# A change to a kernel

A Trainium2 kernel in raw Bass. Each change is traced through the code before it is run; then its result is given, and at the end why.

## The inputs

From the reference program:

~~~python
kernel_name = 'mk_gps_d1_gnn_r16_6e3821'
~~~

The reference program's inputs, by name, type and shape:

~~~text
x: float32 [6250, 256]
src: int32 [106250]
dst: int32 [106250]
edge_attr_64: float32 [106250, 64]
L0_gnn_W: float32 [320, 256]
L0_gnn_b: float32 [256]
L0_gnn_gamma: float32 [256]
L0_gnn_beta: float32 [256]
L0_mix_Wqkv: float32 [1536, 256]
L0_mix_Wout: float32 [256, 512]
L0_mix_bout: float32 [256]
L0_ffn_router_w: float32 [32, 256]
L0_ffn_router_b: float32 [32]
L0_ffn_W1: float32 [32, 256, 64]
L0_ffn_b1: float32 [32, 64]
L0_ffn_W2: float32 [32, 64, 256]
L0_ffn_b2: float32 [32, 256]
~~~

## The kernel

This version passes the check below. Parts that the changes do not touch are left out, as marked.

~~~python
from contextlib import ExitStack
import numpy as np
import concourse.bass as bass
from concourse import mybir
ALU = mybir.AluOpType
ACT = mybir.ActivationFunctionType
AX = mybir.AxisListType
F32 = mybir.dt.float32
F32R = mybir.dt.float32r
I32 = mybir.dt.int32
P = 128
N_NODES = 6250
D = 256
# ... lines 14 to 16 left out
NT = -(-N_NODES // P)
X_LOADS = [(0, 2), (2, 7)] + [(t, t + 7) for t in range(7, NT, 7)]
assert X_LOADS[-1][1] == NT
STORE = 4
STORES = -(-NT // STORE)
Y_PARTS = 5
WINDOW = 32
GROUPS = P // WINDOW
QUADS = 3
PAIR = GROUPS // 2
TILES = GROUPS * QUADS
GROUP_EDGES = QUADS * P
SUPER_EDGES = GROUPS * GROUP_EDGES
NS = 2 * -(-N_EDGES // (2 * SUPER_EDGES))
NI = NS // 2
LAST_GROUPS = -(-(N_EDGES - (NS - 1) * SUPER_EDGES) // GROUP_EDGES)
assert 0 < LAST_GROUPS <= GROUPS
NC = NS * QUADS
RING_CHUNKS = 10
RAW_CHUNKS = 5
RAW = RAW_CHUNKS * GROUPS
RAW_GROUP = 4
# ... lines 39 to 44 stand in the diff
SS_LATER = (3, 6)
CB = 3
CN = NT // CB
C_LAST = NT - CB * (CN - 1)
# ... lines 49 to 66 left out
def program(nc, x, attr, src, dst, base_group, base_row, w_gnn, b_gnn, gamma, beta, wq, wk_t, wv_t,
            wout_t, bout, router_t, router_b, experts, out):
    with ExitStack() as ctx:
        def sb(name, shape, dt=F32):
            return ctx.enter_context(nc.sbuf_tensor(name, shape, dt))
        def sem(name):
            return ctx.enter_context(nc.semaphore(name))
# ... lines 74 to 80 left out
        banks = ctx.enter_context(nc.psum_tensor("banks", [P, 8, 512], F32))
        acc = sb("acc", [P, NT + 1, D])
        ident = sb("ident", [P, P])
        iota = sb("iota", [P, D])
        eps = sb("eps", [P, 2])
# ... lines 86 to 92 left out
        src_i = sb("src_i", [P, NS * TILES], I32)
# ... lines 94 to 137 left out
        XT_PARTS = [(0, 5), (5, 7), (7, 9), (9, 11), (11, STORES)]
# ... lines 139 to 141 left out
        def wait_xt_stored(engine, m):
            lo, hi = XT_PARTS[xt_part(m)]
            engine.wait_ge(xt_stored[xt_part(m)], 16 * (hi - lo))
# ... lines 145 to 154 left out
        measured = sem("measured")
        averaged = sem("averaged")
        rooted = sem("rooted")
        inverted = sem("inverted")
        turned = sem("turned")
        xt_made = sem("xt_made")
        y_summed = sem("y_summed")
        y_made = sem("y_made")
# ... lines 163 to 167 left out
        node_work = sb("node_work", [P, 4 * C_LAST, D])
        class Buffers:
# ... lines 170 to 172 left out
            stats = sb("c_stats", [P, C_LAST, 6])
            moments = sb("c_moments", [P, C_LAST, 2])
            rstd = sb("c_rstd", [P, C_LAST])
# ... lines 176 to 183 left out
            bias = sb("bias", [P, D])
# ... lines 185 to 188 left out
            after = sb("after", [EXPERTS, 1])
# ... lines 190 to 213 left out
        class Semaphores:
# ... lines 215 to 222 left out
            rooted = sem("nodes_rooted")
            inverted = sem("nodes_inverted")
# ... lines 225 to 247 left out
        S = Semaphores()
# ... lines 249 to 256 left out
        AT_ONCE = 8
# ... lines 258 to 281 left out
        def load_packs(sp):
            for e in range(0, EXPERTS, AT_ONCE):
                some = slice(e, e + AT_ONCE)
                sp.dma_start(packs[0:HID, some, :], experts[some, 0:HID, 0:PICK].rearrange("e p n -> p e n")).then_inc(packs_landed, 16)
                sp.dma_start(packs[HID:P, some, 0:KC * HID],
                             experts[some, HID:P, 0:KC * HID].rearrange("e p n -> p e n")).then_inc(packs_landed, 16)
                sp.dma_start(packs[HID:P, some, KC * HID:PICK],
                             experts[some, 0:HID, KC * HID:PICK].rearrange("e p n -> p e n")).then_inc(packs_landed, 16)
# ... lines 290 to 298 left out
        def c_load(sp, n, k, m=CB):
# ... lines 300 to 303 left out
        def c_load_rows(sp, n, k, m=CB):
            if later(k):
                sp.wait_ge(S.rows_added, k)
            sp.dma_start(c_buf.x_rows[:, 0:m, :], x_tiles[:, bass.ds(n * CB, m), :]).then_inc(S.rows_landed, 16)
        def c_mix(pe, n, k, tiles, m=CB):
# ... lines 309 to 311 left out
            for j in tiles:
                out_j = flat(region(j, m))
# ... lines 314 to 361 left out
        def c_copy(act, k, part, m=CB):
# ... lines 363 to 365 left out
            if m == C_LAST:
                tiles = slice(part * 2, part * 2 + 2)
                act.copy(c_buf.xf_t[:, tiles, :], banks[:, tiles, 0:D]).then_inc(S.copied, 1)
            elif part == 0:
                act.copy(c_buf.xf_t[:, 0:2, :], banks[:, 6, :].rearrange("p (j d) -> p j d", d=D)).then_inc(S.copied, 1)
            else:
                act.copy(c_buf.xf_t[:, 2:3, :], turned_region(2, m)).then_inc(S.copied, 1)
        def c_rows(n, m=CB):
            return node_rows[:, bass.ds(n * CB, m), :]
        def c_moments(dve, n, k, which, m=CB):
# ... lines 376 to 389 left out
        def c_root(act, k, which, m=CB):
            act.wait_ge(S.aggregated, k * 2 + which + 1)
            act.activation(c_buf.rstd[:, 0:m], c_buf.moments[:, 0:m, 1], ACT.Sqrt,
                           bias=eps[:, 1 - which:2 - which]).then_inc(S.rooted, 1)
        def c_invert(dve, k, which, m=CB):
            dve.wait_ge(S.rooted, k * 2 + which + 1)
            dve.reciprocal(c_buf.rstd[:, 0:m], c_buf.rstd[:, 0:m]).then_inc(S.inverted, 1)
            dve.wait_ge(S.inverted, k * 2 + which + 1)
# ... lines 398 to 404 left out
        def c_rows_bias(dve, k, m=CB):
            dve.wait_ge(S.rows_landed, k * 16 + 16)
            dve.tensor_tensor(c_buf.x_rows[:, 0:m, :], c_buf.x_rows[:, 0:m, :], c_buf.bias[:, None, :].to_broadcast([P, m, D]),
                              ALU.add).then_inc(S.rows_biased, 1)
# ... lines 409 to 434 left out
        def c_choose(dve, n, k, m=CB):
# ... lines 436 to 454 left out
            dve.tensor_reduce(c_buf.batch_count[:, :], chosen.rearrange("p j e -> p e j"), AX.X, ALU.add).then_inc(S.batch_counted, 1)
# ... lines 456 to 467 left out
        def c_ranks(dve, n, k, m=CB):
# ... lines 469 to 472 left out
            dve.tensor_tensor(c_buf.counted[:, :], c_buf.counted[:, :], c_buf.batch_count[:, :], ALU.add).then_inc(S.batch_added, 1)
# ... lines 474 to 497 left out
        def c_slots(dve, n, k, m=CB):
# ... lines 499 to 504 left out
            dve.tensor_scalar(c_buf.offsets[:, :, :], offsets_region.rearrange("p (c e) -> p c e", c=3), float(P), None, ALU.mult).then_inc(S.offsets_read, 1)
# ... lines 506 to 511 left out
            dve.tensor_tensor(work, work, onehot[:, bass.ds(n * CB, m), :], ALU.mult).then_inc(S.slot_steps, 1)
            dve.wait_ge(S.slot_steps, k * 5 + 5)
            dve.tensor_reduce(c_buf.slot_f[:, 0:m], work, AX.X, ALU.add).then_inc(S.slots_made, 1)
            dve.wait_ge(S.slots_made, k * 2 + 1)
            dve.tensor_copy(slot_i[:, bass.ds(n * CB, m)], c_buf.slot_f[:, 0:m]).then_inc(S.slots_made, 1)
        CLEARS = 4
        def c_clear(dve, done):
# ... lines 519 to 521 left out
            dve.tensor_scalar(c_buf.counted[:, :], reversed_iota[:, :], 0.0, None, ALU.mult).then_inc(done, 1)
# ... lines 523 to 548 left out
        with ExitStack() as ctx_b:
            def sb_b(name, shape, dt=F32):
                return ctx_b.enter_context(nc.sbuf_tensor(name, shape, dt))
            w_edge = sb_b("w_edge", [P, D])
# ... lines 553 to 559 stand in the diff
            mask = sb_b("mask", [P, 2, TILES, WINDOW])
            place_mask = sb_b("place_mask", [P, 2, 2 * P])
            window = sb_b("window", [P, 2, D])
            w_node = place_mask
            b_rows = window[:, 0, :]
            mask_space = mask.rearrange("p h t w -> p (h t w)")
            stats = mask_space[:, 0:A_TILES * 6].rearrange("p (t f) -> p t f", f=6)
# ... lines 567 to 572 stand in the diff
            def average_at(i):
                lo, hi = A_LOADS[i]
                return max(lo - 2, stats_at(i, hi - 1))
            def root_after(i):
                return A_LOADS[i][0]
            def scale_at(i):
                return A_LOADS[i][0]
            XT_FIRST, XT_EARLY = 5, 5
            CLEAR_AT = NT + 8
# ... lines 582 to 592 stand in the diff
            kv_scale = sb_b("kv_scale", [P, HEADS])
            wkv_mean = sb_b("wkv_mean", [P, KC * 2 * HEADS])
            b_steps = sem("b_steps")
# ... lines 596 to 598 left out
            gathered = [sem(f"gathered{c}") for c in range(RING_CHUNKS)]
            edge_summed = sem("edge_summed")
            msg_added = sem("msg_added")
            silu_done = sem("silu_done")
            segments_summed = sem("segments_summed")
# ... lines 604 to 610 left out
            kv_copied = sem("kv_copied")
# ... lines 612 to 639 left out
            HALF = RING // 2
# ... lines 641 to 685 left out
            def run_sync(sp, begin, end, done=0):
                def load(i, part, first=False):
                    if not first:
                        sp.wait_ge(result_made, (i + done) * HALF + (part + 1) * LOAD // 2 - HALF)
                    sp.dma_start(slot_rows[:, part * LOAD:(part + 1) * LOAD, :],
                                 slot_tiles[:, bass.ds(i * RING + part * LOAD, LOAD), :]).then_inc(rows_landed[part], 16)
# ... lines 692 to 707 left out
            def run_tensor(pe, begin, end, done=0):
                def turn(i, q, first=False):
                    pe.wait_ge(slots_normed, (i + done) * HALF + q + 1)
                    if not (first and q < 2):
                        pe.wait_ge(slots_t_made, (i + done) * HALF + q - 1)
                    for a in range(2):
                        for k in range(KC):
                            cols = slice(k * P, (k + 1) * P)
                            ins = pe.transpose(banks[:, q % 2, a * D + k * P:a * D + (k + 1) * P], slot_xf[:, q % 2, a, cols], ident[:, :])
                    ins.then_inc(slots_turned, 1)
# ... lines 718 to 756 left out
            def run_scalar(act, begin, end, done=0):
# ... lines 758 to 764 left out
                def copy_turned(i, q, first=False):
                    act.wait_ge(slots_turned, (i + done) * HALF + q + 1)
                    if not (first and q < 2):
                        act.wait_ge(hidden_summed, (i + done) * HALF + q - 1)
                    act.copy(slot_xt[:, q % 2, :, :], banks[:, q % 2, :].rearrange("p (a d) -> p a d", a=2)).then_inc(slots_t_made, 1)
                def relu_hidden(i, q, first=False):
# ... lines 771 to 773 left out
                    act.activation(hidden_t[:, q % 2, :], banks[:, 2 + q % 2, 0:P], ACT.Relu,
                                   bias=b1_pairs[:, bass.ds(i * HALF + q, 1)]).then_inc(hidden_t_made, 1)
# ... lines 776 to 795 left out
            def run_vector(dve, begin, end, done=0):
                def norm_slots(i, q, first=False):
# ... lines 798 to 808 left out
                    dve.tensor_scalar(chosen_rows[:, q % PICKED, :], ones[:, :], chosen_pairs[:, bass.ds(i * HALF + q, 1)], None,
                                      ALU.mult).then_inc(chosen_spread, 1)
                def add_result(i, q, first=False):
# ... lines 812 to 818 left out
                    dve.scalar_tensor_tensor(out=result[:, r:r + 2, :], in0=banks[:, b:b + 2, 0:D], scalar=0.0, in1=slot_rows[:, c:c + 2, 0:D],
                                             op0=ALU.max, op1=ALU.add).then_inc(result_made, 1)
# ... lines 821 to 834 left out
            def begin_sync(sp, again):
                if not again:
                    sp.wait_ge(segments_summed, NC)
# ... lines 838 to 853 left out
            def begin_scalar(act, again):
                act.wait_ge(b1_summed, again + 1)
                act.copy(b1_pairs[:, :], banks[:, 0, 0:SLOT_TILES // 2]).then_inc(b1_made, 1)
                act.wait_ge(packs_landed, 16 * PACK_LOADS * (again + 1))
                act.wait_ge(experts_known, 2 * (again + 1))
                if not again:
                    act.wait_ge(segments_summed, NC)
                    act.wait_ge(S.logits_summed, CN)
                act.wait_ge(b1_made, again + 1)
            def begin_vector(dve, again):
# ... lines 864 to 871 left out
                dve.scalar_tensor_tensor(out=more_f[:, :], in0=banks[:, 1, P:P + 1], scalar=float(MAIN * RING), in1=c_buf.clean[:, :],
                                         op0=ALU.is_gt, op1=ALU.mult).then_inc(experts_known, 1)
# ... lines 874 to 886 left out
                if not again:
                    dve.wait_ge(S.turned, 2 * CN)
                    dve.wait_ge(segments_summed, NC)
            with nc.Block(no_gpsimd_drain=True) as block:
                @block.sync
                def _(sp):
# ... lines 893 to 906 left out
                    def store_xt(m):
                        lo, hi = m * STORE, min(m * STORE + STORE, NT)
                        sp.wait_ge(xt_made, hi)
                        sp.dma_start(xt_tiles[:, lo:hi, :], acc[:, lo:hi, :]).then_inc(xt_stored[xt_part(m)], 16)
                    def store_y(m):
                        lo, hi = m * STORE, min(m * STORE + STORE, NT)
                        sp.wait_ge(y_made, hi)
                        sp.dma_start(y_tiles[:, lo:hi, :], y[:, lo % Y_RING:lo % Y_RING + hi - lo, :]).then_inc(y_stored[m % Y_PARTS], 16)
                    sp.dma_start(w_node[:, :, :], w_gnn[0:D, :].rearrange("(k p) n -> p k n", p=P)).then_inc(first_landed, 16)
                    sp.dma_start(b_rows[:, :], b_gnn.to_broadcast([P, D])).then_inc(first_landed, 16)
# ... lines 917 to 924 left out
                    sp.wait_ge(measured, NT)
# ... lines 926 to 942 left out
                    for n in range(NC):
# ... lines 944 to 947 left out
                            load_kv((n - KV_AT) // 2 + 2)
                        if n == 0:
                            sp.wait_ge(zeroed, 2)
# ... lines 951 to 956 stand in the diff
                        b = batch_at(n, 2)
                        if b is not None:
                            c_load(sp, b + 1, b + 1, CB if b + 1 < CN - 1 else C_LAST)
# ... lines 960 to 967 left out
                def _(pool):
                    def gather(n):
                        c = n % RING_CHUNKS
                        if n >= RING_CHUNKS:
                            pool.wait_ge(segments_summed, n + 1 - RING_CHUNKS)
                        for g in range(gathers_of(n)):
                            pool.indirect_dma_start(
                                msg[:, c, g, :], None, y_dram,
                                bass.IndirectOffsetOnAxis(ap=src_i[:, n * GROUPS + g:n * GROUPS + g + 1], axis=0)).then_inc(gathered[c], 16)
                    def gather_raw(r):
# ... lines 978 to 983 stand in the diff
                            pool.wait_ge(x_landed[i % 2], 16 * (i // 2))
                        pool.dma_start(x_all[:, lo:hi, :], x_tiles[:, lo:hi, :]).then_inc(x_landed[i % 2], 16)
                    load_x(0)
                    load_x(1)
                    pool.memset(ident[:, :], 0.0).then_inc(pool_consts, 1)
                    pool.memset(tri[:, :], 1.0).then_inc(pool_consts, 1)
                    pool.memset(ones[:, :], 1.0).then_inc(consts_made, 1)
                    pool.memset(eps[:, 0:1], LN_EPS).then_inc(consts_made, 1)
                    pool.memset(eps[:, 1:2], GNN_EPS).then_inc(consts_made, 1)
                    pool.wait_ge(pool_consts, 2)
                    pool.affine_select(out=ident[:, :], in_=ident[:, :], compare_op=ALU.not_equal, fill=1.0, base=0,
# ... lines 995 to 1006 left out
                    pool.dma_start(src_i[:, :], src).then_inc(src_landed, 16)
# ... lines 1008 to 1010 left out
                    pool.dma_start(base_i[:, :], base_group.to_broadcast([P, NS * GROUPS])).then_inc(edges_landed, 16)
                    for g in range(GROUPS):
                        pool.dma_start(base_row_i[g * WINDOW:(g + 1) * WINDOW, :],
                                       base_row[g:g + 1, :].to_broadcast([WINDOW, NS])).then_inc(edges_landed, 16)
# ... lines 1015 to 1020 stand in the diff
                        gather(n)
                    pool.wait_ge(slots_emptied, 16 * EMPTIES)
                    for t in range(NT):
# ... lines 1024 to 1028 left out
                def _(pe):
                    def edge_products(n):
                        s, k = divmod(n, QUADS)
# ... lines 1032 to 1035 left out
                        for g in range(PAIR):
                            for a in range(2):
                                rows = slice(a * D_EDGE, (a + 1) * D_EDGE)
# ... lines 1039 to 1041 left out
                    def segment_sums(n):
# ... lines 1043 to 1051 left out
                        ins.then_inc(segments_summed, 1)
# ... lines 1053 to 1059 left out
                    def keys_values(u):
# ... lines 1061 to 1065 left out
                        if u >= 2:
                            pe.wait_ge(kv_copied, u - 1)
# ... lines 1068 to 1071 left out
                    def dots(t):
                        pe.wait_ge(v_scaled, t + 1)
                        for h in range(HEADS):
                            lanes = slice(h % 2 * DH, (h % 2 + 1) * DH)
                            head = slice(h * DH, (h + 1) * DH)
# ... lines 1077 to 1093 left out
                    def turn(j):
                        for i, (lo, hi) in enumerate(X_LOADS):
                            if j == lo:
                                pe.wait_ge(x_landed[i % 2], 16 * (i // 2 + 1))
# ... lines 1098 to 1114 stand in the diff
                    for _ in range(WARM_UP):
                        pe.matmul(banks[:, 6, 0:P], ident[:, :], ident[:, :], start=True, stop=True)
                    pe.wait_ge(first_landed, 16 * 2)
                    pe.wait_ge(consts_made, 7)
                    for k in range(KC):
                        ins = pe.matmul(banks[:, 7, 0:D], ones[:, :], w_node[:, k, :], start=(k == 0), stop=(k == KC - 1))
                    ins.then_inc(w_summed, 1)
                    turn(0)
                    pe.wait_ge(w_centred, 1)
                    for j in range(A_TILES):
                        if j + 1 < A_TILES:
                            turn(j + 1)
                        multiply(j)
                    pe.wait_ge(w_edge_landed, 32)
                    pe.wait_ge(xt_made, A_TILES)
                    edge_products(0)
                    for n in range(NC):
# ... lines 1132 to 1138 left out
                        if n == 0:
                            pe.wait_ge(y_made, A_TILES)
# ... lines 1141 to 1145 left out
                            ins.then_inc(wkv_summed, 1)
                        u = n - KV_AT
                        if 0 <= u < KV_UNITS:
# ... lines 1149 to 1154 stand in the diff
                            mix_weights()
                        if n == FIND_MISSED + STEPS:
                            pe.wait_ge(c_ready, 1)
# ... lines 1158 to 1226 left out
                    run_tensor(pe, 0, MAIN)
                @block.vector
                def _(dve):
# ... lines 1230 to 1236 stand in the diff
                    def make_mask(s):
                        if s >= 2:
                            dve.wait_ge(segments_summed, (s - 1) * QUADS)
# ... lines 1240 to 1246 left out
                    def add_blocks(s):
# ... lines 1248 to 1253 left out
                        both = acc[:, bass.ds(block, 2), :]
                        dve.tensor_tensor(both, both, banks[:, 4 + s % 2, :].rearrange("p (b d) -> p b d", b=2), ALU.add).then_inc(acc_added, 1)
                    def head_variances(t):
# ... lines 1257 to 1259 left out
                        dve.tensor_reduce(head_var[:, :], squares.rearrange("p (g d) -> p g d", d=DH), AX.X, ALU.add).then_inc(var_summed, 1)
                    def scale_values(t):
                        dve.wait_ge(heads_rooted, t + 1)
                        dve.reciprocal(head_var[:, :], head_var[:, :]).then_inc(heads_inverted, 1)
# ... lines 1264 to 1266 left out
                        dve.tensor_tensor(kv_scale[:, :], head_var[:, 0:HEADS], head_var[:, HEADS:2 * HEADS], ALU.mult).then_inc(scale_made, 1)
# ... lines 1268 to 1271 left out
                        dve.tensor_tensor(scaled_v[:, r, :].rearrange("p (g d) -> p g d", d=DH), kv[:, r, 0:INNER].rearrange("p (g d) -> p g d", d=DH),
                                          kv_scale[:, :, None].to_broadcast([P, HEADS, DH]), ALU.mult).then_inc(v_scaled, 1)
# ... lines 1274 to 1300 left out
                    def find_missed(c):
# ... lines 1302 to 1308 left out
                        if c in (1, 2, 3):
                            values, bound, op = ((work, float(2 * P), ALU.is_lt), (rel[:, :, :], 0.0, ALU.is_ge),
                                                 (rel[:, :, :], float(WINDOW), ALU.is_lt))[c - 1]
                            link(dve.scalar_tensor_tensor(out=missed[:, :, :], in0=values, scalar=bound, in1=missed[:, :, :],
                                                          op0=op, op1=ALU.mult))
                        if c == 3:
                            link(dve.tensor_scalar(missed[:, :, :], missed[:, :, :], -1.0, 1.0, ALU.mult, ALU.add))
                        if c == 4:
                            link(dve.scalar_tensor_tensor(out=missed[:, :, :], in0=dst_s, scalar=float(PAD_DST), in1=missed[:, :, :],
                                                          op0=ALU.is_lt, op1=ALU.mult))
                            link(dve.tensor_reduce(miss_sum[:, 0:1], missed[:, :, :].rearrange("p s t -> p (s t)"), AX.X, ALU.add))
                        if c == 5:
                            slope = float(P * CB // 2)
                            link(dve.tensor_scalar(block_f[:, :], iota[:, 0:NS], slope, slope * (1 - 2 * C_FIRST), ALU.mult, ALU.add))
                            link(dve.tensor_scalar(block_f[:, :], block_f[:, :], float(P * CB * (NI - 1 - C_FIRST)), None, ALU.min))
                            link(dve.tensor_tensor(work, dst_s, block_f[:, :, None].to_broadcast(wide), ALU.is_lt))
                            link(dve.tensor_reduce(miss_sum[:, 1:2], work.rearrange("p s t -> p (s t)"), AX.X, ALU.add))
                            link(dve.tensor_tensor(miss_sum[:, 0:1], miss_sum[:, 0:1], miss_sum[:, 1:2], ALU.add))
# ... lines 1327 to 1329 left out
                    def stats_of(t):
                        for i, (lo, hi) in enumerate(X_LOADS):
                            if t == lo:
                                dve.wait_ge(x_landed[i % 2], 16 * (i // 2 + 1))
# ... lines 1334 to 1361 stand in the diff
                    for i in range(2):
                        for t in range(*X_LOADS[i]):
                            stats_of(t)
                        average(i)
                    def prepare(c):
# ... lines 1367 to 1370 left out
                        if c == 1:
                            dve.wait_ge(edges_landed, 16 * (2 + GROUPS))
                            dve.wait_ge(turned, NT)
                            link(dve.tensor_copy(base_f[:, :, :], base_i.rearrange("p (s g) -> p s g", g=GROUPS)))
                        if c == 2:
                            link(dve.tensor_tensor(rel.rearrange("p s (k g) -> p s k g", g=GROUPS), dst_i.rearrange("p (s k g) -> p s k g", k=QUADS, g=GROUPS),
                                                   base_f[:, :, None, :].to_broadcast([P, NS, QUADS, GROUPS]), ALU.subtract))
                        if c == 3:
                            link(dve.tensor_scalar(block_i[:, :], base_i.rearrange("p (s g) -> p s g", g=GROUPS)[:, :, 0], 7, None,
# ... lines 1380 to 1384 left out
                        if c == 5:
                            link(dve.tensor_scalar(block_f[:, :], block_f[:, :], float(P), None, ALU.mult))
                            link(dve.tensor_copy(c_buf.row_node[:, :], base_row_i[:, :]))
                        if c in (6, 7):
                            for g in range((c - 6) * 2, (c - 6) * 2 + 2):
                                lanes = slice(g * WINDOW, (g + 1) * WINDOW)
                                ins = dve.tensor_scalar(c_buf.row_node[lanes, :], c_buf.row_node[lanes, :], row[lanes, :], float(-g * WINDOW), ALU.add, ALU.add)
                            link(ins)
# ... lines 1393 to 1398 stand in the diff
                    for j in range(A_TILES + 1):
                        for i, (lo, hi) in enumerate(A_LOADS):
                            for t in range(lo, hi):
                                if i >= 2 and j == stats_at(i, t):
                                    stats_of(t)
                            if i >= 2 and j == average_at(i):
                                average(i)
                            if j == scale_at(i):
                                invert_roots(i)
                        if j >= 1:
                            scale_and_bias(j - 1)
                        if j >= NT + 1:
                            prepare(j - NT - 1)
                    def centre_weights(c):
                        k, part = divmod(c, 2)
                        w_heads = wkv[:, k, :].rearrange("p (h d) -> p h d", d=DH)
                        mean = wkv_mean[:, k * 2 * HEADS:(k + 1) * 2 * HEADS]
                        if part == 0:
                            dve.wait_ge(wkv_summed, 1)
                            w_k = wkv[:, k, :].rearrange("p (b n) -> p b n", b=2)
                            link(dve.scalar_tensor_tensor(out=w_k, in0=banks[:, 2:4, :], scalar=-1.0 / D, in1=w_k, op0=ALU.mult, op1=ALU.add))
                            link(dve.tensor_reduce(mean, w_heads, AX.X, ALU.add))
                        else:
                            link(dve.tensor_scalar(mean, mean, 1.0 / DH, None, ALU.mult))
                            dve.tensor_tensor(w_heads, w_heads, mean[:, :, None].to_broadcast([P, 2 * HEADS, DH]), ALU.subtract).then_inc(centred_weights, 1)
                    def centre_queries():
                        mean = wkv_mean[:, 0:PAIRS]
                        dve.wait_ge(consts_landed, 16 * N_CONSTS)
                        link(dve.tensor_reduce(mean, wq_sb[:, :, :], AX.X, ALU.add))
                        link(dve.tensor_scalar(mean, mean, 1.0 / D, None, ALU.mult))
                        dve.tensor_tensor(wq_sb[:, :, :], wq_sb[:, :, :], mean[:, :, None].to_broadcast([P, PAIRS, D]),
# ... lines 1430 to 1436 stand in the diff
                        s = supertile_at(n, 2)
                        if s is not None:
                            make_place(s)
# ... lines 1440 to 1524 left out
                def _(act):
                    def silu(n):
                        c = n % RING_CHUNKS
                        act.wait_ge(msg_added, n + 1)
                        act.activation(msg[:, c, :, :], msg[:, c, :, :], ACT.Silu).then_inc(silu_done, 1)
                    def copy_window(s):
                        act.wait_ge(segments_summed, (s + 1) * QUADS)
                        if s >= 2:
                            act.wait_ge(placed, s - 1)
                        act.copy(window[:, s % 2, :], banks[:, 4 + s % 2, 0:D]).then_inc(window_copied, 1)
                    def copy_kv(u):
                        t, part = divmod(u, 2)
# ... lines 1537 to 1540 left out
                        act.copy(kv[:, r, part * INNER:(part + 1) * INNER], banks[:, 2 + u % 2, :]).then_inc(kv_copied, 1)
                    def square(t):
                        act.wait_ge(kv_copied, (t + 1) * 2)
                        if t >= 1:
                            act.wait_ge(var_summed, t)
                        act.activation(squares[:, :], kv[:, t % KV, :], ACT.Square).then_inc(squared, 1)
                    def root(t):
# ... lines 1548 to 1561 stand in the diff
                        act.wait_ge(y_summed, hi)
                        hi = hi if hi < NT else NT + 1
                        act.copy(acc[:, lo:hi, :], empty_row[:, None, 0:D].to_broadcast([P, hi - lo, D])).then_inc(acc_cleared, 1)
                    act.wait_ge(consts_made, 3)
                    act.activation(kv_scale[:, 0:2], eps[:, :], ACT.Sqrt, bias=eps[:, 0:1])
                    act.wait_ge(consts_made, 7)
                    act.wait_ge(zeroed, 2)
                    for j in range(A_TILES):
                        copy_turned(j)
                        for i in range(len(A_LOADS)):
                            if j == root_after(i):
                                root_of(i)
                        if 0 <= j - CLEAR_AT < XT_EARLY:
                            clear_acc(j - CLEAR_AT)
                    for n in range(NC):
# ... lines 1577 to 1581 left out
                        if 1 <= u < KV_UNITS + 1:
                            copy_kv(u - 1)
                            if u % 2 == 0:
# ... lines 1585 to 1590 stand in the diff
                        if n == MIX_DOTS:
                            act.wait_ge(dots_out_summed, 1)
                            act.copy(dots_out[:, :, :].rearrange("p (b q) d -> p b (q d)", b=2), banks[:, 6:8, :]).then_inc(dots_out_copied, 1)
# ... lines 1594 to 1654 left out
            with nc.If(any_missed):
                with nc.Block() as block:
# ... lines 1657 to 1662 left out
                    def _(sp):
                        def load(s, pair, half, u):
                            sp.wait_ge(tile_done_g, u + 1)
                            sp.sem_inc(tick, 1)
                            with nc.allow_non_contiguous_dma(reason="one column of indices"):
                                sp.dma_start(index_g[:, :], src[:, bass.ds(u, 1)]).then_inc(edges_loaded_g, 16)
                            sp.dma_start(attr_g[:, :], attr[:, bass.ds(s, 1), bass.ds((pair * 2 + half) * P, P)].rearrange("p s e -> p (s e)")).then_inc(edges_loaded_g, 16)
# ... lines 1670 to 1704 left out
                    def _(dve):
                        def add(s, pair, half, u):
                            dve.wait_ge(product_g, u + 1)
                            dve.wait_ge(gathered_g, (u + 1) * 16)
                            dve.tensor_tensor(msg_g[:, :], msg_g[:, :], banks[:, 0, 0:D], ALU.add).then_inc(added_g, 1)
                            dst_tile = dst_i.rearrange("p (s t) -> p s t", t=TILES)[:, bass.ds(s, 1), bass.ds(pair * 2 + half, 1)].rearrange("p s t -> p (s t)")
                            dve.tensor_copy(wanted[:, :], dst_tile).then_inc(wanted_g, 1)
                            with dve.Fori(0, NT) as b:
# ... lines 1713 to 1719 left out
                                dve.tensor_tensor(block_b, block_b, banks[:, 1:2, 0:D], ALU.add).then_inc(acc_g, 1)
# ... lines 1721 to 1829 left out
~~~

## The check

Each version is built for the chip and then run in the instruction-level simulator with its race detector on. The run must end, and the outputs must be finite and agree with the reference within bounds. A version can fail by a data race, a semaphore race, a deadlock, NaN or inf, wrong values, a read of memory that it has not written, or a refusal by the build. The simulator fills memory that was never written with NaN and refuses most reads of bytes that still belong to an earlier tile.

## Change 1, to the kernel above

~~~diff
--- before.py
+++ after.py
@@ -39,6 +39,11 @@
 A_TILES = NT + RAW
 RAW_LOADS = [(t, min(t + RAW_GROUP, A_TILES)) for t in range(NT, A_TILES, RAW_GROUP)]
 A_LOADS = X_LOADS + RAW_LOADS
+STASH_CHUNKS = (111, 112)
+STASH = len(STASH_CHUNKS) * GROUPS
+STASH_LOADS = [(A_TILES + c * GROUPS, A_TILES + (c + 1) * GROUPS) for c in range(len(STASH_CHUNKS))]
+ALL_LOADS = A_LOADS + STASH_LOADS
+STASH_AT = 103
 KV = 3
 KV_UNITS = 2 * NT
 KV_AT = 5
@@ -553,7 +558,7 @@
             attr_sb = sb_b("attr_sb", [P, 2, QUADS, PAIR, P])
             msg = sb_b("msg", [P, RING_CHUNKS, GROUPS, D])
             ring = msg.rearrange("p c g d -> p (c g d)")
-            Y_RING, XT_RING, Y_BANKS = 20, 16, 6
+            Y_RING, XT_RING, Y_BANKS = 20, 4, 6
             WARM_UP = 4
             assert RAW_CHUNKS * GROUPS + Y_RING <= RING_CHUNKS * GROUPS
             y = ring[:, RAW * D:(RAW + Y_RING) * D].rearrange("p (t d) -> p t d", d=D)
@@ -567,6 +572,7 @@
             moments = mask_space[:, A_TILES * 6:A_TILES * 8].rearrange("p (t f) -> p t f", f=2)
             rstd = mask_space[:, A_TILES * 8:A_TILES * 9]
             raw_landed = [sem(f"raw_landed{i}") for i in range(len(RAW_LOADS))]
+            stash_landed = sem("stash_landed")
             def stats_at(i, t):
                 lo, hi = A_LOADS[i]
                 return lo - 5 + (t - lo) // 2
@@ -582,11 +588,33 @@
             CLEARS_AT = [(5,), (6,), (7,), (8,), (9, 10), (11, 12)]
             assert [m for some in CLEARS_AT for m in some] == list(range(XT_EARLY, STORES))
             def x_of(t):
+                if t >= A_TILES:
+                    return node_work[:, 8 + t - A_TILES, :]
                 return x_all[:, t, :] if t < NT else msg[:, (t - NT) // GROUPS, (t - NT) % GROUPS, :]
             def xt_of(t):
                 return acc[:, t, :] if t < NT else node_work[:, (t - NT) % XT_RING, :]
+            def y_of(t):
+                if t >= A_TILES:
+                    chunk, g = divmod(t - A_TILES, GROUPS)
+                    return msg[:, STASH_CHUNKS[chunk] % RING_CHUNKS, g, :]
+                return y[:, t % Y_RING, :] if t < NT else x_of(t)
+            late_w = node_work[:, 4:6, :]
+            late_b = node_work[:, 6, :]
+            late_stats = node_work[:, 7, 0:STASH * 6].rearrange("p (t f) -> p t f", f=6)
+            late_moments = node_work[:, 7, STASH * 6:STASH * 8].rearrange("p (t f) -> p t f", f=2)
+            late_rstd = node_work[:, 7, STASH * 8:STASH * 9]
+            assert XT_RING <= 4 and 8 + STASH <= 4 * C_LAST
+            def numbers_of(lo, hi):
+                if lo >= A_TILES:
+                    late = slice(lo - A_TILES, hi - A_TILES)
+                    return late_stats[:, late, :], late_moments[:, late, :], late_rstd[:, late]
+                return stats[:, lo:hi, :], moments[:, lo:hi, :], rstd[:, lo:hi]
+            def turn_bank(t):
+                return 2 if t >= A_TILES else t % 2
+            def y_bank(t):
+                return 3 if t >= A_TILES else 2 + t % Y_BANKS
             def gathers_of(n):
-                if n < RAW_CHUNKS:
+                if n < RAW_CHUNKS or n in STASH_CHUNKS:
                     return 0
                 return GROUPS if n < NC - QUADS else LAST_GROUPS
             head_var = sb_b("head_var", [P, 2 * HEADS])
@@ -951,6 +979,7 @@
                         if n % STEPS == 5 and n // STEPS < EMPTIES:
                             empty_slots(sp, n // STEPS)
                         if n == FIND_MISSED:
+                            sp.wait_ge(y_made, A_TILES + STASH)
                             c_load(sp, 0, 0)
                             c_load_rows(sp, 0, 0)
                             load_biases(sp)
@@ -978,6 +1007,11 @@
                         pool.indirect_dma_start(
                             x_of(NT + r), None, x,
                             bass.IndirectOffsetOnAxis(ap=src_i[:, r:r + 1], axis=0)).then_inc(raw_landed[r // RAW_GROUP], 16)
+                    def gather_stash(r):
+                        column = STASH_CHUNKS[r // GROUPS] * GROUPS + r % GROUPS
+                        pool.indirect_dma_start(
+                            x_of(A_TILES + r), None, x,
+                            bass.IndirectOffsetOnAxis(ap=src_i[:, column:column + 1], axis=0)).then_inc(stash_landed, 16)
                     def load_x(i):
                         lo, hi = X_LOADS[i]
                         if i >= 2:
@@ -1015,6 +1049,8 @@
                     pool.wait_ge(src_landed, 16)
                     for r in range(RAW):
                         gather_raw(r)
+                    for r in range(STASH):
+                        gather_stash(r)
                     for part in range(Y_PARTS):
                         pool.wait_ge(y_stored[part], 16 * stores_of(part, Y_PARTS))
                     for n in range(RAW_CHUNKS, NC):
@@ -1098,17 +1134,20 @@
                         for i, (lo, hi) in enumerate(RAW_LOADS):
                             if j == lo:
                                 pe.wait_ge(raw_landed[i], 16 * (hi - lo))
+                        if j == A_TILES:
+                            pe.wait_ge(stash_landed, 16 * STASH)
+                            pe.wait_ge(kv_copied, KV_UNITS)
                         if j >= 2:
-                            pe.wait_ge(xt_made, j - 1)
+                            pe.wait_ge(xt_made, j if j >= A_TILES else j - 1)
                         for k in range(KC):
-                            ins = pe.transpose(banks[:, j % 2, k * P:(k + 1) * P], x_of(j)[:, k * P:(k + 1) * P], ident[:, :])
+                            ins = pe.transpose(banks[:, turn_bank(j), k * P:(k + 1) * P], x_of(j)[:, k * P:(k + 1) * P], ident[:, :])
                         ins.then_inc(turned, 1)
                     def multiply(j):
                         pe.wait_ge(xt_made, j + 1)
                         if j >= Y_BANKS:
-                            pe.wait_ge(y_made, j + 1 - Y_BANKS)
+                            pe.wait_ge(y_made, j if j >= A_TILES else j + 1 - Y_BANKS)
                         for k in range(KC):
-                            ins = pe.matmul(banks[:, 2 + j % Y_BANKS, 0:D], xt_of(j)[:, k * P:(k + 1) * P], w_node[:, k, :],
+                            ins = pe.matmul(banks[:, y_bank(j), 0:D], xt_of(j)[:, k * P:(k + 1) * P], (late_w if j >= A_TILES else w_node)[:, k, :],
                                             start=(k == 0), stop=(k == KC - 1))
                         ins.then_inc(y_summed, 1)
                     pe.wait_ge(consts_made, 4)
@@ -1149,6 +1188,10 @@
                             keys_values(u)
                         if u >= 5 and u % 2 == 1 and (u - 5) // 2 < NT:
                             dots((u - 5) // 2)
+                        if 0 <= n - STASH_AT - 1 < STASH:
+                            multiply(A_TILES + n - STASH_AT - 1)
+                        if 0 <= n - STASH_AT < STASH:
+                            turn(A_TILES + n - STASH_AT)
                         if n == MIX_DOTS:
                             mix_dots()
                         if n == MIX_WEIGHTS:
@@ -1230,7 +1273,9 @@
                     def add_products(n):
                         c = n % RING_CHUNKS
                         dve.wait_ge(edge_summed, n + 1)
-                        if n >= RAW_CHUNKS:
+                        if n in STASH_CHUNKS:
+                            dve.wait_ge(y_made, A_TILES + (STASH_CHUNKS.index(n) + 1) * GROUPS)
+                        elif n >= RAW_CHUNKS:
                             dve.wait_ge(gathered[c], sum(gathers_of(m) for m in range(c, n + 1, RING_CHUNKS)) * 16)
                         m = msg[:, c, :, :].rearrange("p (b g) d -> p b (g d)", b=2)
                         dve.tensor_tensor(m, m, banks[:, 0:2, :], ALU.add).then_inc(msg_added, 1)
@@ -1334,28 +1379,32 @@
                         for i, (lo, hi) in enumerate(RAW_LOADS):
                             if t == lo:
                                 dve.wait_ge(raw_landed[i], 16 * (hi - lo))
-                        dve.bn_stats(stats[:, t, :], x_of(t)).then_inc(measured, 1)
+                        if t == A_TILES:
+                            dve.wait_ge(stash_landed, 16 * STASH)
+                        dve.bn_stats(numbers_of(t, t + 1)[0][:, 0, :], x_of(t)).then_inc(measured, 1)
                     def average(i):
-                        lo, hi = A_LOADS[i]
+                        lo, hi = ALL_LOADS[i]
                         dve.wait_ge(measured, hi)
                         for t in range(lo, hi):
-                            ins = dve.bn_aggr(moments[:, t, :], stats[:, t, :])
+                            some = numbers_of(t, t + 1)
+                            ins = dve.bn_aggr(some[1][:, 0, :], some[0][:, 0, :])
                         ins.then_inc(averaged, 1)
                     def invert_roots(i):
-                        lo, hi = A_LOADS[i]
+                        roots = numbers_of(*ALL_LOADS[i])[2]
                         dve.wait_ge(rooted, i + 1)
-                        dve.reciprocal(rstd[:, lo:hi], rstd[:, lo:hi]).then_inc(inverted, 1)
+                        dve.reciprocal(roots, roots).then_inc(inverted, 1)
                     def scale_and_bias(j):
                         dve.wait_ge(y_summed, j + 1)
-                        for i, (lo, hi) in enumerate(A_LOADS):
+                        for i, (lo, hi) in enumerate(ALL_LOADS):
                             if j == lo:
                                 dve.wait_ge(inverted, i + 1)
+                        if j >= A_TILES and (j - A_TILES) % GROUPS == 0:
+                            dve.wait_ge(segments_summed, STASH_CHUNKS[(j - A_TILES) // GROUPS] + 1 - RING_CHUNKS)
                         if NT > j >= Y_RING and j % STORE == 0:
                             m = (j - Y_RING) // STORE
                             dve.wait_ge(y_stored[m % Y_PARTS], 16 * (m // Y_PARTS + 1))
-                        out_j = y[:, j % Y_RING, :] if j < NT else x_of(j)
-                        dve.scalar_tensor_tensor(out=out_j, in0=banks[:, 2 + j % Y_BANKS, 0:D], scalar=rstd[:, j:j + 1], in1=b_rows,
-                                                 op0=ALU.mult, op1=ALU.add).then_inc(y_made, 1)
+                        dve.scalar_tensor_tensor(out=y_of(j), in0=banks[:, y_bank(j), 0:D], scalar=numbers_of(j, j + 1)[2],
+                                                 in1=late_b if j >= A_TILES else b_rows, op0=ALU.mult, op1=ALU.add).then_inc(y_made, 1)
                     dve.wait_ge(w_summed, 1)
                     dve.scalar_tensor_tensor(out=w_node[:, :, :], in0=banks[:, 7:8, 0:D].to_broadcast([P, KC, D]), scalar=-1.0 / D,
                                              in1=w_node[:, :, :], op0=ALU.mult, op1=ALU.add).then_inc(w_centred, 1)
@@ -1393,6 +1442,8 @@
                         if c == 8:
                             link(dve.tensor_tensor(place[:, :], c_buf.row_node[:, :], block_f[:, :], ALU.subtract))
                         if c == 9:
+                            dve.tensor_copy(late_w[:, :, :], w_node[:, :, :])
+                            dve.tensor_copy(late_b, b_rows)
                             dve.tensor_copy(x_rstd[:, :], rstd[:, 0:NT])
                             link(dve.tensor_scalar(head_eps[:, :], moments[:, 0:NT, 1], LN_EPS, HEAD_EPS, ALU.add, ALU.mult))
                     assert RAW >= 11
@@ -1430,7 +1481,16 @@
                                           ALU.subtract).then_inc(centred_weights, 1)
                     make_mask(0)
                     for n in range(NC):
+                        if 0 <= n - STASH_AT - 2 < STASH:
+                            scale_and_bias(A_TILES + n - STASH_AT - 2)
                         add_products(n)
+                        r = n - STASH_AT + 4
+                        if 0 <= r < STASH:
+                            stats_of(A_TILES + r)
+                        if 0 <= r < STASH and r % GROUPS == GROUPS - 1:
+                            average(len(A_LOADS) + r // GROUPS)
+                        if 0 <= r - 4 < STASH and r % GROUPS == 0:
+                            invert_roots(len(A_LOADS) + r // GROUPS - 1)
                         s = supertile_at(n, -1)
                         if s is not None and s >= 1:
                             make_mask(s)
@@ -1548,14 +1608,14 @@
                         act.wait_ge(var_summed, t + 1)
                         act.activation(head_var[:, :], head_var[:, :], ACT.Sqrt, bias=head_eps[:, t:t + 1], scale=1.0 / DH).then_inc(heads_rooted, 1)
                     def root_of(i):
-                        lo, hi = A_LOADS[i]
+                        some = numbers_of(*ALL_LOADS[i])
                         act.wait_ge(averaged, i + 1)
-                        act.activation(rstd[:, lo:hi], moments[:, lo:hi, 1], ACT.Sqrt, bias=eps[:, 0:1]).then_inc(rooted, 1)
+                        act.activation(some[2], some[1][:, :, 1], ACT.Sqrt, bias=eps[:, 0:1]).then_inc(rooted, 1)
                     def copy_turned(j):
                         act.wait_ge(turned, j + 1)
                         if j >= NT + XT_RING:
                             act.wait_ge(y_summed, j + 1 - XT_RING)
-                        act.copy(xt_of(j), banks[:, j % 2, 0:D]).then_inc(xt_made, 1)
+                        act.copy(xt_of(j), banks[:, turn_bank(j), 0:D]).then_inc(xt_made, 1)
                     def clear_acc(m):
                         lo, hi = m * STORE, min(m * STORE + STORE, NT)
                         wait_xt_stored(act, m)
@@ -1585,6 +1645,10 @@
                                 square((u - 2) // 2)
                         if u >= 3 and u % 2 == 1 and (u - 3) // 2 < NT:
                             root((u - 3) // 2)
+                        if 0 <= n - STASH_AT < STASH:
+                            copy_turned(A_TILES + n - STASH_AT)
+                        if n in (STASH_AT, STASH_AT + GROUPS):
+                            root_of(len(A_LOADS) + (n - STASH_AT) // GROUPS)
                         s = supertile_at(n, COPY_WINDOW)
                         if s is not None:
                             copy_window(s)
~~~

### Trace

1. Hunks, in order.
 - Constants: `STASH_CHUNKS = (111, 112)`, STASH = 8, two `STASH_LOADS` of 4 tiles, `STASH_AT = 103`.
 - `XT_RING` goes from 16 to 4 (slots of `node_work`).
 - New semaphore `stash_landed`.
 - `x_of`, `y_of`, `late_*`, `numbers_of`, `turn_bank` (2), `y_bank` (3), `gathers_of` (0 for the stash).
 - sync: `wait_ge(y_made, A_TILES + STASH)` before the first `c_load`.
 - pool: `gather_stash`, eight indirect DMAs.
 - PE: `turn` and `multiply` get late waits and banks, called at n = 103..111.
 - DVE: `add_products` wait, `stats_of`, `average`, `invert_roots`, `scale_and_bias`, copies in `prepare(9)`, calls in the edge loop.
 - ACT: `root_of`, `copy_turned`, calls at n = 103..110.

2. Numbers. NT = 49, RAW = 20, A_TILES = 69, CN = 16, C_LAST = 4. `node_work` has 16 rows of 256. Rows 0..3 are the xt ring, 4..5 `late_w`, 6 `late_b`, row 7 holds 48 + 16 + 8 = 72 numbers, and rows 8..15 are the eight x tiles. `8 + STASH <= 4 * C_LAST` is 16 <= 16. No overlap and no out-of-range index. No SBUF is added.

3. Does the ring of 4 break pass A? `copy_turned(53)` writes slot 0, last used by tile 49, and waits `y_summed >= 50`, which is `multiply(49)`. PE issues `turn(j+1)` then `multiply(j)`. `turn(54)` needs `xt_made` 53, so PE passes `multiply(49)` without needing copy 53. Last: copy 68 waits 65, slot 3, previous tile 64. The same formula covers tile 69: slot 0, previous 65, wait 66. Sound.

4. Stash x tiles. `column = STASH_CHUNKS[r // GROUPS] * GROUPS + r % GROUPS` gives 444..451, matching the column `n * GROUPS + g` of `gather`. The DMAs follow `pool.wait_ge(src_landed, 16)`. All eight increment `stash_landed`, and both readers wait for 128, the full total. The Trainium skill warns that a partial count on a shared semaphore proves nothing; here only the whole sum is waited on. Rows 8..15 are written by nobody else in the printed part of pass A, as the ring ends at row 3.

5. Late weights. `dve.tensor_copy(late_w...)` runs in `prepare(9)`, at j = 59, after the `w_centred` and `first_landed` stages. It has no increment of its own. What orders it before PE reads `late_w` at n = 104? `multiply(69)` waits `y_made >= 69`, whose last increment is `scale_and_bias(68)` at j = 69, on the DVE's strict FIFO, behind the linked instruction of the same `prepare(9)`; the Trainium skill's VectorE page has the next op start only when the pipe empties, so a long chain of later ops stands between. `place_mask` and `window` are overwritten only later in the edge loop. `late_b` is read by the DVE itself, many instructions afterwards.

6. Statistics. r = n - 99. `stats_of(69..76)` run at n = 99..106. `average(13)` at n = 102 waits `measured` 73, which tiles 69..72 complete; `average(14)` at n = 106 waits 77. A_LOADS has 8 + 5 = 13 entries, so index 13 and counts of 14 agree. ACT `root_of(13)` at n = 103 waits `averaged` 14, `root_of(14)` at 107 waits 15. DVE `invert_roots(13)` at n = 103 (r = 4), `invert_roots(14)` at 107 (r = 8), waiting `rooted` 14 and 15. At r = 12 the guard `0 <= r - 4 < STASH` fails. `scale_and_bias(69)` and `(73)` wait `inverted` 14 and 15.

7. Same-iteration coupling: can it cycle? At n = 103 DVE adds chunk 103, then `invert_roots(13)` waits for ACT iteration 103. ACT does `copy_kv(97)` (u = 98 < 99) before `copy_turned(69)`, which waits `turned` 70. PE `turn(69)` waits `kv_copied` 98, just supplied by that copy, and `xt_made` 69. `keys_values(97)` was at PE n = 102. The chain closes if no PE instruction of iteration 103 ahead of `turn` needs DVE or ACT work placed after these calls; masks come at `supertile_at(n, -1)`, the `dots` call at n = 103 is absent because u is even. The window copy and place offsets are left out.
 At n = 107: DVE top does `scale_and_bias(71)`, giving `y_made` 72. PE `multiply(72)` waits 72, then `turn(73)` waits `xt_made` 73 from ACT 106. ACT copies 73 and runs `root_of(14)`; DVE inverts. It advances.
 Last: `turn(76)` at 110, `multiply(76)` at 111, `scale_and_bias(76)` at 112.

8. PSUM. Bank 2: `turn(70)` waits `xt_made` 70, meaning ACT has read tile 69. Bank 3: `multiply(70)` waits `y_made` 70, so DVE has read tile 69. Entry is guarded by all 98 kv copies, so both kv banks are evacuated. Each matmul starts with `start=(k == 0)`, so the bits are cleared. Do other users take banks 2 or 3 between n = 103 and 112? Edge products use 0 and 1, `segment_sums` 4 and 5, `dots_out` 6 and 7. The bank of `mix_weights` and the value of `MIX_WEIGHTS` are left out; this remains open.

9. The destination. `y_of` gives msg slots 111 % 10 = 1 and 112 % 10 = 2. `scale_and_bias(69)` waits `segments_summed` 102, so chunk 101 has left slot 1; tile 73 waits 103 for chunk 102. At DVE n = 105 PE has room to reach the sum of chunk 101, provided its lag is not above three; that line is left out. `add_products(111)` waits `y_made` 73, made at n = 108; `add_products(112)` waits 77, made at the top of n = 112 on the same queue. No self-deadlock.
 Chunk 121 reuses slot 1: the pool waits `segments_summed` 112, and the `gathered[1]` sum skips chunk 111 on both sides through `gathers_of`.

10. Release of `node_work`. sync waits `y_made` 77 before `c_load`. That count follows the last `multiply`, hence the last read of xt, `late_w` and rows 8..15, and it is the last read of `late_b` and `late_rstd`. If `FIND_MISSED` is below 112, sync stalls ahead of attr loads; two supertiles are buffered, but the constant is left out. Since weight mixing follows `dots(48)` at n = 106, an early value looks unlikely.

11. Operand rules. ACT and DVE read PSUM fp32, one PSUM input each; the pool touches none. The scalar `late_rstd[:, late]` is [P, 1]. All tiles start at partition 0.

12. Weighing. Every printed count, slot and bank handover agrees. The riskiest new access is the overlay of `node_work` by the stash against the later `c_load`, closed by `sp.wait_ge(y_made, A_TILES + STASH)`; the open points are the bank of `mix_weights` and the unseen offsets, where a deadlock or bank conflict could hide. The forecast is a pass.

Verdict before the run: it passes the check (chance of passing: 71 in 100).

### Result

The version passed the check. It also gave the right result on a Trainium2 chip.

## Why change 1 passed

A near version failed with a data race:

~~~text
RaceCondition: Single-core race (core 0)
READ(msg) without proper synchronization with prior op WRITE(msg) which is DVE instruction #699, but this READ is only synchronized with DVE instructions through #697.
[cut]
~~~

From that version to this one:

~~~diff
--- before.py
+++ after.py
@@ -1274,5 +1274,7 @@
                         c = n % RING_CHUNKS
                         dve.wait_ge(edge_summed, n + 1)
-                        if n >= RAW_CHUNKS:
+                        if n in STASH_CHUNKS:
+                            dve.wait_ge(y_made, A_TILES + (STASH_CHUNKS.index(n) + 1) * GROUPS)
+                        elif n >= RAW_CHUNKS:
                             dve.wait_ge(gathered[c], sum(gathers_of(m) for m in range(c, n + 1, RING_CHUNKS)) * 16)
                         m = msg[:, c, :, :].rearrange("p (b g) d -> p b (g d)", b=2)
~~~

The weakest place is chunk 112. Its last tile, 76, is written into `msg` by `scale_and_bias(76)` at the top of n = 112, and `add_products(112)`, next on the same DVE queue, reads that slot. The deciding rule is on the VectorE page: queue order and the DRAIN do not make a same-engine read-after-write safe. The message applies it too.

The line that holds is `dve.wait_ge(y_made, A_TILES + (STASH_CHUNKS.index(n) + 1) * GROUPS)`: 73 for chunk 111, 77 for chunk 112.

Without it the near version falls to the `gathered[c]` wait. `gathers_of` is 0 for chunks 2 and 112, so the sum covers chunks 12 to 102, ten of them: 10 * 4 * 16 = 640, already met for `add_products(102)`.

The message says the read of `msg` follows DVE write #699 but is synchronised only through #697. #699 fits `scale_and_bias(76)`, and #697 is an earlier instruction, at or after `scale_and_bias(75)`, since `add_products(111)` also lies between the two: `multiply(76)` waits `y_made` 76, and `scale_and_bias(76)` waits `y_summed` 77, which orders tiles up to 75. Chunk 111 is ordered even then, because `multiply(73)` waits `y_made` 73. The message does not name the instructions.

The trace in hindsight. The forecast was right. Step 9 came nearest: "`add_products(112)` waits 77, made at the top of n = 112 on the same queue". It tested that wait only for self-deadlock, not for the read-after-write it closes, and step 12 ranked the `node_work` overlay first.

Step 5 leans on the pipe emptying, which the VectorE page says is no data fence; for `late_b` the `link` behind the copies in `prepare(9)` closes it already, and `dve.wait_ge(y_summed, j + 1)` covers it again, since `multiply(69)` waited `y_made` 69.

Steps 5, 7, 8, 9 and 10 rest partly on left-out lines: the `place_mask` overwrites, supertile offsets, the `mix_weights` bank, the PE lag and `FIND_MISSED`. The pass settles those doubts for this version; the chip run gave the right result.

To carry over. When a buffer's producer moves from a DMA to the same VectorE queue that consumes it, check that a wait that covers the last write (here one on its own semaphore) or an explicit drain stands between that write and the consumer. Look hardest at the last tile, which no later cross-engine wait covers.
